# A change to a kernel

A Trainium2 kernel in raw Bass. Each change is traced through the code before it is run; then its result is given, and at the end why.

## The inputs

From the reference program:

~~~python
kernel_name = 'mk_adj_ffn_d1_adj_r2_c212f1'
_drawn_inputs = setup_inputs
def setup_inputs(seed: int=0):
    np.random.seed(seed)
    _w = jnp.asarray
    def _rec_inputs():
        import jax
        import jax.numpy as jnp
        _gk = jax.random.key(seed)
        x = -0.0005207 + 1.001 * jax.random.normal(jax.random.fold_in(_gk, 1), (16, 512, 128), jnp.float32)
        _a = jax.random.bernoulli(jax.random.fold_in(_gk, 2), 0.00390625, (16, 512, 512))
        _a = jnp.logical_or(_a, jnp.swapaxes(_a, -1, -2))
        _a = jnp.logical_or(_a, jnp.eye(512, dtype=bool))
        adj = _a.astype(jnp.int32)
        return (x, adj)
    x, adj = _rec_inputs()
    def _L0_gnn_setup():
        import jax, jax.numpy as jnp
        import numpy as np
        B, N, F_IN, F_OUT, H = (8, 512, 128, 128, 4)
        HD = F_OUT // H
        NEG_SLOPE = 0.2
        key = jax.random.key(seed)
        k1, k2, k3 = jax.random.split(key, 3)
        x = jax.random.normal(k1, (B, N, F_IN), dtype=jnp.float32)
        adj = jnp.ones((B, N, N), dtype=jnp.int32)
        W = jax.random.normal(k2, (F_IN, F_OUT), dtype=jnp.float32) / np.sqrt(F_IN)
        a = jax.random.normal(k3, (H, 2 * HD), dtype=jnp.float32) * np.sqrt(2.0 / (H + 2 * HD))
        return {'x': x, 'adj': adj, 'W': W, 'a': a}
    _L0_gnn_all = _L0_gnn_setup()
    _L0_gnn_in = {k: v for k, v in _L0_gnn_all.items() if k in ('W', 'a')}
    del _L0_gnn_all
    def _L0_ffn_setup():
        import jax, jax.numpy as jnp
        import numpy as np
        B, S, D, H, E, K = (8, 4096, 128, 512, 8, 2)
        key = jax.random.key(seed)
        ks = jax.random.split(key, 7)
        s_in = 1.0 / np.sqrt(D)
        s_hid = 1.0 / np.sqrt(H)
        return {'x': jax.random.normal(ks[0], (B, S, D), dtype=jnp.float32), 'Wg': jax.random.uniform(ks[1], (E, D), jnp.float32, -s_in, s_in), 'bg': jax.random.uniform(ks[2], (E,), jnp.float32, -s_in, s_in), 'W1': jax.random.uniform(ks[3], (E, H, D), jnp.float32, -s_in, s_in), 'b1': jax.random.uniform(ks[4], (E, H), jnp.float32, -s_in, s_in), 'W2': jax.random.uniform(ks[5], (E, D, H), jnp.float32, -s_hid, s_hid), 'b2': jax.random.uniform(ks[6], (E, D), jnp.float32, -s_hid, s_hid)}
    _L0_ffn_all = _L0_ffn_setup()
    _L0_ffn_in = {k: v for k, v in _L0_ffn_all.items() if k in ('Wg', 'bg', 'W1', 'b1', 'W2', 'b2')}
    del _L0_ffn_all
    return {'x': x, 'adj': adj, 'L0_gnn_W': _L0_gnn_in['W'], 'L0_gnn_a': _L0_gnn_in['a'], 'L0_ffn_Wg': _L0_ffn_in['Wg'], 'L0_ffn_bg': _L0_ffn_in['bg'], 'L0_ffn_W1': _L0_ffn_in['W1'], 'L0_ffn_b1': _L0_ffn_in['b1'], 'L0_ffn_W2': _L0_ffn_in['W2'], 'L0_ffn_b2': _L0_ffn_in['b2']}
def setup_inputs(seed=0):
    import zlib
    import numpy as np
    out = dict(_drawn_inputs(seed))
    spreads = {}
    factors = {'L0_ffn_b1': 4.41, 'L0_ffn_b2': 3.514}
    for name, (base, spread) in spreads.items():
        noise = np.random.default_rng([zlib.crc32(name.encode()), seed]).standard_normal(out[name].shape)
        drawn = base * np.exp(spread * noise) if base else spread * noise
        out[name] = jnp.asarray(drawn.astype(out[name].dtype))
    for name, factor in factors.items():
        out[name] = (out[name] * factor).astype(out[name].dtype)
    return out
~~~

## The kernel

This version passes the check below. Parts that the changes do not touch are left out, as marked.

~~~python
from contextlib import ExitStack
import concourse.bass as bass
from concourse import mybir
ALU = mybir.AluOpType
ACT = mybir.ActivationFunctionType
AX = mybir.AxisListType
F32 = mybir.dt.float32
BF16 = mybir.dt.bfloat16
FP16 = mybir.dt.float16
I32 = mybir.dt.int32
U16 = mybir.dt.uint16
U8 = mybir.dt.uint8
FP8 = mybir.dt.float8e4
P = 128
NB = 16
N = 512
D = 128
NT = N // P
H = 4
HD = D // H
E = 8
HID = 512
NC = HID // P
TOK = NB * N
TILES = TOK // P
EPS = 1e-5
SLOPE = 0.2
SHIFT = 60.0
VW = 2 * (HD + 1)
BLK = 256
BT = BLK // P
CAP = TOK + BLK
BLOCKS = 2 * TOK // BLK + E - 1
TAB = BLOCKS + 1
STEPS = 8
XS_ROWS = E * CAP + BLK
ROW = D + 2
XSCALE = 1024.0
C_ID, C_TRI, C_SEL, C_MASK, C_REV, C_BASE, C_TOK, C_IOTA, C_HALF, C_ONE = range(10)
_W = [P, P, H * P, H, E, E, TILES, TAB, NT, P]
_O = [sum(_W[:k]) for k in range(len(_W))]
NCONST = sum(_W)
# ... lines 43 to 45 left out
    def put(k, v):
        c[:, _O[k]:_O[k] + _W[k]] = v
# ... lines 48 to 61 left out
    def __init__(self, base, i=None, unroll=2):
        self.p, self.q = base % 2, base % 4
        if i is None:
            self.n, self.h, self.f = base, base // 2, base // 4
        else:
            self.n, self.h = i * unroll + base, i * (unroll // 2) + base // 2
            self.f = i * (unroll // 4) + base // 4
def ge(eng, sem, value):
    if isinstance(value, int) and value <= 0:
        return
    eng.wait_ge(sem, value)
def hold(eng, sem, value, turns):
    if isinstance(value, int) and value <= 0:
        return
    eng.wait_ge(sem, value)
    eng.sem_inc(turns, 1)
class Chain:
    def __init__(self, eng, sem, per, n):
        self.eng, self.sem, self.per, self.n, self.k = eng, sem, per, n, 0
    def did(self, ins):
        self.k += 1
        ins.then_inc(self.sem, 1)
    def now(self):
        return self.n * self.per + self.k
    def wait(self):
        self.eng.wait_ge(self.sem, self.now())
    def after(self, k):
        self.eng.wait_ge(self.sem, self.n * self.per + k)
SIGNS = H * NT
PAIRS = H // 2
EDGE = 0x8181
LN_STEPS, S_STEPS, MX_STEPS, ARG_STEPS, X_STEPS, ATT_STEPS, ROUTE_STEPS, PLACE_STEPS = 8, 5, 2, 6, 2, 4, 13, 10
def build(nc, x, adj, W, a, Wg, bg, W1, b1, W2, b2, const, out):
    with ExitStack() as ctx:
        def sb(name, shape, dt=F32):
            return ctx.enter_context(nc.sbuf_tensor(name, shape, dt))
        def ps(name, shape, dt=F32):
            return ctx.enter_context(nc.psum_tensor(name, shape, dt))
        def sem(name):
            return ctx.enter_context(nc.semaphore(name))
        xs = nc.dram_tensor("expert_rows", [XS_ROWS, ROW], F32, kind="Internal").ap()
        ybuf = nc.dram_tensor("expert_out", [2 * TOK, D], F32, kind="Internal").ap()
        cst = sb("cst", [P, NCONST])
        def C(k, rows=P):
            return cst[0:rows, _O[k]:_O[k] + _W[k]]
# ... lines 107 to 112 left out
        xr = sb("xr", [P, TILES, D])
        adji = sb("adji", [P, 2, NT, N], I32)
        edge = sb("edge", [P, 2, NT, N], U16)
        G = sb("G", [P, 2, H, NT, N], BF16)
# ... lines 117 to 132 left out
        V = sb("V", [P, 2, 2, NT, H, VW])
        V3 = sb("V3", [P, 2, NT, H, VW], BF16)
        T = sb("T", [P, NT, H, 2, HD + 1])
# ... lines 136 to 148 left out
        OH = sb("OH", [P, 2, NT, E])
        g2 = sb("g2", [P, NT, E])
        sel = sb("sel", [P, NT, E], BF16)
        dm = sb("dm", [P, NT])
        ed = sb("ed", [P, NT])
        den = sb("den", [P, NT])
        PR = sb("PR", [P, 2, TILES])
        pos = sb("pos", [P, NT, E])
        carry = sb("carry", [P, E])
        prod = sb("prod", [P, 2, NT, E])
        slotf = sb("slotf", [P, 2, NT])
        idx = sb("idx", [P, 2, 2, NT], I32)
        rowt = sb("rowt", [P, 2, NT, ROW])
        Wr = sb("Wr", [P, D])
        WT = sb("WT", [P, D])
# ... lines 164 to 186 left out
        tf = sb("tf", [P, 8, TAB])
        cube = sb("cube", [P, TAB, E])
        cnt = sb("cnt", [P, 6, E])
        cnti = sb("cnti", [P, 2, E], I32)
        tab = sb("tab", [P, 2, TAB], I32)
        padrow = sb("padrow", [P, BT, ROW])
        h32 = Gf[:, 0:2 * NC * BLK].rearrange("p (a c n) -> p a c n", a=2, c=NC)
        hp = G[:, :, :, :, :].rearrange("p a h t n -> p (a h t n)")[:, 4 * NC * BLK:8 * NC * BLK] \
            .bitcast(FP16).rearrange("p (a q c n) -> p a q c n", a=2, q=2, c=NC)
        xb = sb("xb", [P, 4, BT, ROW])
        xt = sb("xt", [P, 2, 2, BLK], FP16)
        ysb = sb("ysb", [P, 4, BT, D])
        bk = sb("bk", [P, 2, BT])
        bidx = sb("bidx", [P, 4, BT], I32)
        yin = adji[:, :, :, :].rearrange("p a t n -> p (a t n)").bitcast(F32) \
            .rearrange("p (b k t d) -> p b k t d", b=4, k=2, d=D)
        bank = [ps(f"bank{k}", [P, 512]) for k in range(8)]
        zb = [bank[0], bank[1], bank[0], bank[1]]
        Ob = [bank[2], bank[3]]
        TR = bank[4]
        HP = bank[5]
        GS = bank[6]
        MS = bank[7]
# ... lines 210 to 225 left out
        names = """ld_const ld_small ld_w1 ld_w2 ld_x0 ld_x1 ld_adj0 ld_adj1
# ... lines 227 to 231 left out
            ln2 rstd2 nb2_ready xn2_ready x2T_ready xn2T_ready gate_ready route_steps dm_ready place_steps ed_ready rank_ready
            hi_ready lo_ready scattered0 scattered1 tab_steps ends_ready tab_ready pads_ready
            ld_rows0 ld_rows1 ld_rows2 ld_rows3 bt_ready xt_ready up_ready hid_ready split_steps down_ready y_ready
            bidx_steps back0 back1 back2 back3 ld_y0 ld_y1 ld_y2 ld_y3 first_ready second_ready final_ready stored0 stored1 stored2 stored3 pool_turns dve_turns pe_turns"""
        S = {n: sem(n) for n in names.split()}
        ld_adj = [S["ld_adj0"], S["ld_adj1"]]
        scattered = [S["scattered0"], S["scattered1"]]
        ld_rows = [S[f"ld_rows{k}"] for k in range(4)]
        back = [S[f"back{k}"] for k in range(4)]
        ld_y = [S[f"ld_y{k}"] for k in range(4)]
        stored = [S[f"stored{k}"] for k in range(4)]
        xd = x.rearrange("b (t p) d -> p (b t) d", p=P)
        outd = out.rearrange("b (t p) d -> p (b t) d", p=P)
        adjd = adj.rearrange("b (t p) n -> b p t n", p=P)
        yd = ybuf.rearrange("(k t p) d -> p k t d", k=2, p=P)
        XSPLIT = 3 * NT
        SMALL = 8
        def slots(eng, body, ahead, behind):
            start = behind + 3
            pairs = (NB - ahead - start) // 2
            for s in range(-ahead, start):
                body(lambda k, s=s: Batch(s + k) if 0 <= s + k < NB else None)
            with eng.Fori(0, pairs) as i:
                for u in range(2):
                    body(lambda k, u=u: Batch(start + u + k, i))
            for s in range(start + 2 * pairs, NB + behind):
                body(lambda k, s=s: Batch(s + k) if 0 <= s + k < NB else None)
        def blocks(eng, body):
            for k in range(4):
                body(Batch(k))
            with eng.Fori(0, BLOCKS // 4 - 1) as i:
                for k in range(4):
                    body(Batch(4 + k, i, 4))
            for k in range(BLOCKS // 4 * 4, BLOCKS):
                body(Batch(k))
        def steps(eng, body):
            def fixed(s, first):
                at = lambda k: Batch(s + k) if 0 <= s + k < BLOCKS else None
                at.first = first
                return at
            def looped(u, i):
                at = lambda k: Batch(2 + u + k, i, STEPS)
                at.first = u == 0
                return at
            for s in range(-2, 2):
                body(fixed(s, s == -2))
            with eng.Fori(0, (BLOCKS - 4) // STEPS) as i:
                for u in range(STEPS):
                    body(looped(u, i))
            rest = 2 + (BLOCKS - 4) // STEPS * STEPS
            for s in range(rest, BLOCKS):
                body(fixed(s, s == rest))
        def pad_rows(eng, experts):
            eng.wait_ge(S["ends_ready"], 1)
            for e in experts:
                r = eng.value_load(cnti[0:1, 0, e:e + 1], min_val=e * CAP, max_val=e * CAP + TOK)
                eng.dma_start(xs[bass.ds(r, BLK), :].rearrange("(t p) w -> p t w", p=P), padrow[:, :, :]) \
                   .then_inc(S["pads_ready"], 16)
        block = ctx.enter_context(nc.Block())
        @block.sync
        def _(sp):
            sp.dma_start(cst[:, :], const).then_inc(S["ld_const"], 16)
            sp.dma_start(Wr[:, :], W).then_inc(S["ld_small"], 16)
            for k in range(2):
                for h in range(H):
                    lo = HD * (1 - k)
                    sp.dma_start(acol[HD * h:HD * (h + 1), k:k + 1],
                                 a[h:h + 1, lo:lo + HD].rearrange("h d -> d h")).then_inc(S["ld_small"], 16)
            sp.dma_start(Wgr[:, :], Wg).then_inc(S["ld_small"], 16)
            sp.dma_start(b1r[:, :], b1.rearrange("e (c p) -> (e c) p", p=P)).then_inc(S["ld_small"], 16)
            sp.dma_start(W1r, W1.rearrange("e (c p) d -> p (e c) d", p=P)).then_inc(S["ld_w1"], 16)
            sp.dma_start(W2r, W2.rearrange("e d h -> d e h")).then_inc(S["ld_w2"], 16)
            sp.dma_start(xr[:, 0:XSPLIT, :], xd[:, 0:XSPLIT, :]).then_inc(S["ld_x0"], 16)
            def load_adj(B):
                ge(sp, S["edge_ready"], B.n - 1)
                sp.dma_start(adji[:, B.p], adjd[bass.ds(B.n, 1)].rearrange("b p t n -> p (b t) n")) \
                  .then_inc(ld_adj[B.p], 16)
            load_adj(Batch(0))
            load_adj(Batch(1))
            sp.dma_start(xr[:, XSPLIT:TILES, :], xd[:, XSPLIT:TILES, :]).then_inc(S["ld_x1"], 16)
            with sp.Fori(0, (NB - 2) // 2) as i:
                load_adj(Batch(2, i))
                load_adj(Batch(3, i))
            pad_rows(sp, range(E // 2))
            sp.dma_start(xs[E * CAP:E * CAP + BLK, :].rearrange("(t p) w -> p t w", p=P), padrow[:, :, :]) \
              .then_inc(S["pads_ready"], 16)
            sp.wait_ge(S["tab_ready"], 1)
            sp.wait_ge(S["pads_ready"], 16 * (E + 1))
            sp.wait_ge(scattered[0], 16 * 2 * NT * NB // 2)
            sp.wait_ge(scattered[1], 16 * 2 * NT * NB // 2)
            def load_rows(B):
                ge(sp, S["bt_ready"], B.n - 3)
                ge(sp, S["bidx_steps"], B.n * 2 - 6)
                r = sp.value_load(tab[0:1, 0, bass.ds(B.n, 1)], min_val=0, max_val=E * CAP)
                sp.dma_start(xb[:, B.q], xs[bass.ds(r, BLK), :].rearrange("(t p) w -> p t w", p=P)) \
                  .then_inc(ld_rows[B.q], 16)
            blocks(sp, load_rows)
            for k in range(4):
                sp.wait_ge(back[k], 16 * BT * ((BLOCKS + 3 - k) // 4))
            def load_y(n, q, k):
                ge(sp, stored[k], q * 16)
                for c in range(2):
                    sp.dma_start(yin[:, k, c], yd[:, c, bass.ds(n * NT, NT), :]).then_inc(ld_y[k], 16)
            for k in range(4):
                load_y(k, 0, k)
            with sp.Fori(1, 4) as q:
                for k in range(4):
                    load_y(q * 4 + k, q, k)
            for k in range(4):
                sp.wait_ge(stored[k], 16 * 4)
        @block.gpsimd
        def _(pool):
            def rstd(name, mv, rs, B, ready, scale=1.0):
                hold(pool, ready, B.n * LN_STEPS + LN_STEPS, S["pool_turns"])
                c = Chain(pool, S[name], 2, B.n)
                c.did(pool.tensor_scalar(rs[:, :], mv[:, :, 1], scale ** -2, EPS * scale ** -2,
                                         ALU.mult, ALU.add))
                hold(pool, S[name], c.now(), S["pool_turns"])
                c.did(pool.tensor_tensor(rs[:, :], rs[:, :], C(C_HALF), ALU.pow))
            def rstd1(L):
                hold(pool, S["xn_ready"], L.n * NT, S["pool_turns"])
                hold(pool, S["nb1_ready"], L.n, S["pool_turns"])
                rstd("rstd1", mv1, rs1, L, S["ln1"])
            def rstd2(Q):
                hold(pool, S["xn2_ready"], Q.n * NT, S["pool_turns"])
                hold(pool, S["nb2_ready"], Q.n, S["pool_turns"])
                rstd("rstd2", mv2, rs2, Q, S["ln2"], XSCALE)
            def low_part(M):
                hold(pool, S["v_steps"], M.n * X_STEPS + X_STEPS, S["pool_turns"])
                hold(pool, S["o_ready"], (M.n - 1) * NT, S["pool_turns"])
                pool.tensor_tensor(V[:, M.p, 1].rearrange("p t h v -> p (t h v)"),
                                   V[:, M.p, 0].rearrange("p t h v -> p (t h v)"),
                                   Vhi[:, M.p, 0].rearrange("p t h v -> p (t h v)"), ALU.subtract) \
                    .then_inc(S["rest_ready"], 1)
            def scatter(Z, j):
                if j == 0:
                    hold(pool, S["place_steps"], Z.n * PLACE_STEPS + PLACE_STEPS, S["pool_turns"])
                    hold(pool, S["lo_ready"], Z.n + 1, S["pool_turns"])
                for k in range(2):
                    pool.indirect_dma_start(
                        xs, bass.IndirectOffsetOnAxis(ap=idx[:, Z.p, k, j:j + 1], axis=0),
                        rowt[:, Z.p, j, :], None).then_inc(scattered[Z.p], 16)
            def low_rows(Q):
                hold(pool, S["hi_ready"], Q.n + 1, S["pool_turns"])
                pool.tensor_tensor(rowt[:, Q.p, :, D // 2:D].bitcast(FP16), xn2[:, :, :],
                                   rowt[:, Q.p, :, 0:D // 2].bitcast(FP16), ALU.subtract) \
                    .then_inc(S["lo_ready"], 1)
            def add(R, half):
                hold(pool, S["att_steps"], R.n * ATT_STEPS + 2 * half + 2, S["pool_turns"])
                xh = xr[:, bass.ds(R.n * NT + 2 * half, 2), :]
                pool.tensor_tensor(xh, xh, att[:, 2 * half:2 * half + 2, :], ALU.add).then_inc(S["x1_ready"], 1)
            def body(at):
                p2, p0, m1, m2, m3, m4 = at(2), at(0), at(-1), at(-2), at(-3), at(-4)
# ... lines 385 to 404 left out
            pool.dma_start(b2b[:, :, :].rearrange("p e d -> p (e d)"),
                           b2.rearrange("e d -> (e d)").partition_broadcast(P)).then_inc(S["small_ready"], 16)
            pool.dma_start(bgb[:, :], bg.partition_broadcast(P)).then_inc(S["small_ready"], 16)
            slots(pool, body, 2, 4)
            def send(B):
                hold(pool, S["bidx_steps"], B.n * 2 + 2, S["pool_turns"])
                hold(pool, S["y_ready"], B.n + 1, S["pool_turns"])
                for t in range(BT):
                    pool.indirect_dma_start(
                        ybuf, bass.IndirectOffsetOnAxis(ap=bidx[:, B.q, t:t + 1], axis=0),
                        ysb[:, B.q, t, :], None, bounds_check=2 * TOK - 1, oob_is_err=False) \
                        .then_inc(back[B.q], 16)
            blocks(pool, send)
        @block.scalar
        def _(act):
            act.wait_ge(S["scale_ready"], 1)
            for u in range(2 * E):
                act.wait_ge(S["w_pe"], u + 1)
                dst = W1h[:, 0, u, :] if u < E else W2h[:, 0, u - E, :, :].rearrange("p c d -> p (c d)")
                act.activation(dst, bank[u % 4][:, :], ACT.Copy,
                               scale=sc[:, 3:4] if u < E else sc[:, 7:8]).then_inc(S["w_act"], 1)
            def sign(M, k):
                h = k // NT
                if k == 0:
                    ge(act, S["o_ready"], (M.n - 1) * NT)
                if k % NT == 0:
                    act.wait_ge(S["z_ready"], M.n * H + h + 1)
                for mt in (k % NT, k % NT + 1):
                    act.activation(Gs[:, M.p, h // 2, mt, :, h % 2], zb[h][:, :], ACT.Sign,
                                   bias=s2c[:, M.p, mt, h:h + 1]).then_inc(S["z_used"], 1)
            def normalise(dst, src, rs, nb, ready):
                for j in range(NT):
                    act.activation(dst[:, j, :], src[:, j, :], ACT.Identity, bias=nb[:, j:j + 1],
                                   scale=rs[:, j:j + 1]).then_inc(ready, 1)
            def normalised(L):
                act.wait_ge(S["nb1_ready"], L.n + 1)
                ge(act, S["xT_ready"], L.n)
                normalise(xn, xr[:, bass.ds(L.n * NT, NT), :], rs1, nb1, S["xn_ready"])
            def normalised2(Q):
                act.wait_ge(S["nb2_ready"], Q.n + 1)
                ge(act, S["x2T_ready"], Q.n)
                ge(act, S["lo_ready"], Q.n)
                normalise(xn2, xr[:, bass.ds(Q.n * NT, NT), :], rs2, nb2, S["xn2_ready"])
            def copy_xT(F):
                act.wait_ge(S["xT_ready"], F.n + 1)
                ge(act, S["h_ready"], F.n)
                act.activation(xnT[:, :], TR[:, :], ACT.Copy).then_inc(S["xnT_ready"], 1)
            def copy_x2T(Q):
                act.wait_ge(S["x2T_ready"], Q.n + 1)
                ge(act, S["gate_ready"], Q.n)
                act.activation(xn2T[:, :], TR[:, :], ACT.Copy).then_inc(S["xn2T_ready"], 1)
            def copy_rows(F):
                act.wait_ge(S["sT_ready"], F.n + 1)
                ge(act, S["z_ready"], (F.n - 1) * H)
                act.activation(rows[0:24, F.p, :], rowp, ACT.Copy).then_inc(S["rows_ready"], 1)
            def exponentials(M):
                act.wait_ge(S["arg_steps"], M.n * ARG_STEPS + ARG_STEPS)
                ge(act, S["t_steps"], (M.n - 1) * NT)
                act.activation(Ex[:, M.p], arg[:, :, :, :], ACT.Exp).then_inc(S["exp_ready"], 1)
            def weights(Z):
                act.wait_ge(S["dm_ready"], Z.n + 1)
                ge(act, S["place_steps"], Z.n * PLACE_STEPS - 4)
                act.activation(ed[:, :], dm[:, :], ACT.Exp).then_inc(S["ed_ready"], 1)
            def high_rows(Q):
                act.wait_ge(S["xn2_ready"], Q.n * NT + NT)
                ge(act, scattered[Q.p], Q.h * 16 * 2 * NT)
                act.activation(rowt[:, Q.p, :, 0:D // 2].bitcast(FP16), xn2[:, :, :], ACT.Copy) \
                   .then_inc(S["hi_ready"], 1)
# ... lines 473 to 501 left out
            def hidden(at):
                X, U = at(2), at(1)
                if X:
                    act.wait_ge(S["bt_ready"], X.n + 1)
                    ge(act, S["up_ready"], (X.n - 1) * NC)
                    act.activation(xt[:, X.p], XTp[X.p], ACT.Copy).then_inc(S["xt_ready"], 1)
                if U:
                    ge(act, S["split_steps"], (U.n - 1) * 2)
# ... lines 510 to 516 left out
            pad_rows(act, range(E // 2, E))
            act.wait_ge(S["tab_ready"], 1)
            steps(act, hidden)
            def first(n, q, k):
                act.wait_ge(ld_y[k], q * 32 + 32)
                for j in range(NT):
                    act.activation(yin[:, k, 0, j, :], yin[:, k, 0, j, :], ACT.Copy,
                                   scale=PR[:, 0, bass.ds(n * NT + j, 1)]).then_inc(S["first_ready"], 1)
            def store(n, k):
                act.wait_ge(S["final_ready"], n + 1)
                act.dma_start(outd[:, bass.ds(n * NT, NT), :], yin[:, k, 1]).then_inc(stored[k], 16)
            for k in range(4):
                first(k, 0, k)
                if k:
                    store(k - 1, k - 1)
            with act.Fori(1, 4) as q:
                for k in range(4):
                    first(q * 4 + k, q, k)
                    store(q * 4 + k - 1, (k - 1) % 4)
            store(15, 3)
        @block.vector
        def _(dve):
            dve.wait_ge(S["ld_const"], 16)
            for dst, src in ((identb, ident), (identh, ident), (trib, C(C_TRI)), (onesb, C(C_ONE)),
                             (selb, C(C_SEL))):
                dve.tensor_copy(dst[:, :], src).then_inc(S["const_ready"], 1)
            dve.memset(rows[:, :, :], 0.0).then_inc(S["const_ready"], 1)
            dve.tensor_copy(carry[:, :], C(C_BASE)).then_inc(S["const_ready"], 1)
            dve.memset(padrow[:, :, 0:D], 0.0).then_inc(S["const_ready"], 1)
            dve.memset(padrow[:, :, D:D + 1], float(2 * TOK)).then_inc(S["const_ready"], 1)
            dve.memset(padrow[:, :, D + 1:D + 2], 0.0).then_inc(S["const_ready"], 1)
            dve.wait_ge(S["const_ready"], 10)
            dve.wait_ge(S["ld_small"], 16 * (2 * H + 3))
            k = Chain(dve, S["prep_step"], 0, 0)
# ... lines 551 to 597 left out
            def stats(c, src, bs, mv, js):
                for j in js:
                    c.did(dve.bn_stats(bs[:, j, :], src[:, j, :]))
                hold(dve, c.sem, c.now(), S["dve_turns"])
                for j in js:
                    c.did(dve.bn_aggr(mv[:, j, :], bs[:, j, :]))
            def shift(nb, mv, rs, rstd_ready, nb_ready, used, B):
                dve.wait_ge(rstd_ready, B.n * 2 + 2)
                ge(dve, used, B.n * NT)
                dve.scalar_tensor_tensor(nb[:, :], mv[:, :, 0], -1.0, rs[:, :], ALU.mult, ALU.mult).then_inc(nb_ready, 1)
            def edges(M):
                dve.wait_ge(ld_adj[M.p], M.h * 16 + 16)
                ge(dve, S["o_ready"], (M.n - 1) * NT)
                dve.tensor_scalar(edge[:, M.p], adji[:, M.p], 0.0, float(EDGE), ALU.not_equal, ALU.mult) \
                   .then_inc(S["edge_ready"], 1)
            def mask(M, g):
                dve.wait_ge(S["z_used"], M.n * SIGNS + (g + 1) * 2 * NT)
                dve.wait_ge(S["edge_ready"], M.n + 1)
                w = Gw[:, M.p, g].rearrange("p t n -> p (t n)")
                dve.tensor_tensor(w, w, edge[:, M.p].rearrange("p t n -> p (t n)"), ALU.bitwise_and) \
                   .then_inc(S["g_ready"], 1)
            def scaled_sums(R, nt):
                dve.wait_ge(S["o_ready"], R.n * NT + nt + 1)
                if nt == 0:
                    dve.wait_ge(S["exp_ready"], R.n + 1)
                f = Ex[:, R.p, 2:4, nt, :].rearrange("p q h -> p h q").unsqueeze(3).to_broadcast([P, H, 2, HD + 1])
                dve.tensor_tensor(T[:, nt], Ob[nt % 2][:, 0:H * VW].rearrange("p (h q v) -> p h q v", q=2, v=HD + 1),
                                  f, ALU.mult).then_inc(S["t_steps"], 1)
            def residual(R, half):
                ts = slice(2 * half, 2 * half + 2)
                dve.wait_ge(S["t_steps"], R.n * NT + 2 * half + 2)
                dve.tensor_tensor(T[:, ts, :, 0, :], T[:, ts, :, 0, :], T[:, ts, :, 1, :], ALU.subtract) \
                   .then_inc(S["sum_ready"], 1)
# ... lines 631 to 641 left out
            def stats1(L, js):
                if isinstance(L.n, int):
                    dve.wait_ge(S["ld_x0"], 16)
                    if L.n * NT >= XSPLIT:
                        dve.wait_ge(S["ld_x1"], 16)
                c = Chain(dve, S["ln1"], LN_STEPS, L.n)
                c.k = 2 * js[0]
                if js[0] == 0:
                    hold(dve, S["nb1_ready"], L.n, S["dve_turns"])
                stats(c, xr[:, bass.ds(L.n * NT, NT), :], bs1, mv1, js)
            def stats2(R, half):
                c = Chain(dve, S["ln2"], LN_STEPS, R.n)
                c.k = 4 * half
                hold(dve, S["x1_ready"], R.n * 2 + half + 1, S["dve_turns"])
                if half == 0:
                    hold(dve, S["nb2_ready"], R.n, S["dve_turns"])
                stats(c, xr[:, bass.ds(R.n * NT, NT), :], bs2, mv2, [2 * half, 2 * half + 1])
            def shift1(L):
                shift(nb1, mv1, rs1, S["rstd1"], S["nb1_ready"], S["xn_ready"], L)
            def shift2(Q):
                shift(nb2, mv2, rs2, S["rstd2"], S["nb2_ready"], S["xn2_ready"], Q)
# ... lines 663 to 674 left out
            def largest(F):
                mc = Chain(dve, S["mx_steps"], MX_STEPS, F.n)
                dve.wait_ge(S["rows_ready"], F.n + 1)
                mc.did(dve.tensor_reduce(mx[:, :], mxT, AX.X, ALU.max))
            def diagonal(F):
                mc = Chain(dve, S["mx_steps"], MX_STEPS, F.n)
                mc.k = 1
                mc.wait()
                ge(dve, S["S_ready"], F.n)
                mc.did(dve.tensor_scalar(diag[:, :], C(C_ID, H)[:, 0:H], mx[:, 0:1], None, ALU.mult))
# ... lines 685 to 708 left out
            def third_part(M):
                dve.wait_ge(S["rest_ready"], M.n + 1)
                dve.tensor_tensor(V3[:, M.p].rearrange("p t h v -> p (t h v)"),
                                  V[:, M.p, 1].rearrange("p t h v -> p (t h v)"),
                                  Vhi[:, M.p, 1].rearrange("p t h v -> p (t h v)"), ALU.subtract) \
                   .then_inc(S["part3_ready"], 1)
# ... lines 715 to 743 left out
            def difference(Q):
                dve.wait_ge(S["route_steps"], Q.n * ROUTE_STEPS + 8)
                ge(dve, S["ed_ready"], Q.n)
                dve.tensor_tensor(dm[:, :], m01[:, 1, :], m01[:, 0, :], ALU.subtract).then_inc(S["dm_ready"], 1)
            def positions(Z):
                pc = Chain(dve, S["place_steps"], PLACE_STEPS, Z.n)
                dve.wait_ge(S["ed_ready"], Z.n + 1)
                pc.did(dve.tensor_scalar(den[:, :], ed[:, :], 1.0, None, ALU.add))
                dve.wait_ge(S["rank_ready"], Z.n + 1)
                pc.did(dve.tensor_tensor(pos[:, :, :], rkp, carry[:, :].unsqueeze(1).to_broadcast([P, NT, E]),
                                         ALU.add))
                pc.wait()
                pc.did(dve.tensor_tensor(carry[:, :], totp, carry[:, :], ALU.add))
                pc.did(dve.reciprocal(PR[:, 0, bass.ds(Z.n * NT, NT)], den[:, :]))
            def chosen(Z):
                pc = Chain(dve, S["place_steps"], PLACE_STEPS, Z.n)
                pc.k = 4
                pc.after(2)
                pc.did(dve.tensor_tensor(prod[:, :, :, :], OH[:, :, :, :],
                                         pos[:, :, :].unsqueeze(1).to_broadcast([P, 2, NT, E]), ALU.mult))
            def places(Z):
                pc = Chain(dve, S["place_steps"], PLACE_STEPS, Z.n)
                pc.k = 5
                pc.wait()
                pc.did(dve.tensor_tensor(PR[:, 1, bass.ds(Z.n * NT, NT)], ed[:, :],
                                         PR[:, 0, bass.ds(Z.n * NT, NT)], ALU.mult))
                pc.did(dve.tensor_reduce(slotf[:, :, :], prod[:, :, :, :], AX.X, ALU.add))
                ge(dve, scattered[Z.p], Z.h * 16 * 2 * NT)
                pc.did(dve.tensor_copy(rowt[:, Z.p, :, D + 1], v01[:, 0, :]))
                pc.did(dve.tensor_copy(rowt[:, Z.p, :, D], C(C_TOK)[:, bass.ds(Z.n * NT, NT)]))
            def indices(Z):
                pc = Chain(dve, S["place_steps"], PLACE_STEPS, Z.n)
                pc.k = 9
                pc.after(7)
                pc.did(dve.tensor_copy(idx[:, Z.p], slotf[:, :, :]))
# ... lines 779 to 863 left out
            t = Chain(dve, S["tab_steps"], 0, 0)
            dve.wait_ge(S["place_steps"], NB * PLACE_STEPS)
            def step(ins):
                t.did(ins)
                t.wait()
# ... lines 869 to 887 left out
            step(dve.scalar_tensor_tensor(tf[:, 4, :], tf[:, 2, :], float(BLK), tf[:, 3, :], ALU.mult, ALU.add))
            step(dve.tensor_scalar(tab[:, 0, :], tf[:, 4, :], float(E * CAP), None, ALU.min))
            step(dve.tensor_scalar(tab[:, 1, :], tf[:, 0, :], float(E - 1), None, ALU.min))
            step(dve.tensor_scalar(tf[:, 5, :], tf[:, 0, :], -1.0, float(E), ALU.mult, ALU.add))
            dve.sem_inc(S["tab_ready"], 1)
            def split(U):
                dve.wait_ge(S["hid_ready"], U.n * NC + NC)
                ge(dve, S["down_ready"], U.n - 1)
                c = Chain(dve, S["split_steps"], 2, U.n)
                c.did(dve.tensor_copy(hp[:, U.p, 0], h32[:, U.p]))
                c.wait()
                c.did(dve.tensor_tensor(hp[:, U.p, 1], h32[:, U.p], hp[:, U.p, 0], ALU.subtract))
            def work(at):
                X, U, Y = at(2), at(1), at(0)
                if U:
                    dve.wait_ge(ld_rows[U.q], U.f * 16 + 16)
                    ge(dve, back[U.q], U.f * 16 * BT)
                    c = Chain(dve, S["bidx_steps"], 2, U.n)
                    c.did(dve.tensor_scalar(bk[:, U.p, :], xb[:, U.q, :, D + 1], tf[:, 5, bass.ds(U.n, 1)],
                                            float(TOK), ALU.not_equal, ALU.mult))
                if U:
                    c.wait()
                    c.did(dve.tensor_tensor(bidx[:, U.q, :], bk[:, U.p, :], xb[:, U.q, :, D], ALU.add))
                    split(U)
                if Y:
                    ex = dve.value_load(tab[0:1, 1, bass.ds(Y.n, 1)], min_val=0, max_val=E - 1)
                    dve.wait_ge(S["down_ready"], Y.n + 1)
                    ge(dve, back[Y.q], Y.f * 16 * BT)
                    dve.scalar_tensor_tensor(ysb[:, Y.q], Yp[Y.p], sc[:, 11:12],
                                             b2b[:, bass.ds(ex, 1), :].to_broadcast([P, BT, D]),
                                             ALU.mult, ALU.add).then_inc(S["y_ready"], 1)
            steps(dve, work)
            def second(n, q, k):
                dve.wait_ge(ld_y[k], q * 32 + 32)
                for j in range(NT):
                    dve.scalar_tensor_tensor(yin[:, k, 1, j, :], yin[:, k, 1, j, :], PR[:, 1, bass.ds(n * NT + j, 1)],
                                             xr[:, bass.ds(n * NT + j, 1), :].rearrange("p a d -> p (a d)"),
                                             ALU.mult, ALU.add).then_inc(S["second_ready"], 1)
                dve.wait_ge(S["first_ready"], n * NT + NT)
                dve.wait_ge(S["second_ready"], n * NT + NT)
                yk = yin[:, k].rearrange("p c t d -> p c (t d)")
                dve.tensor_tensor(yk[:, 1], yk[:, 1], yk[:, 0], ALU.add).then_inc(S["final_ready"], 1)
            with dve.Fori(0, 4) as q:
                for k in range(4):
                    second(q * 4 + k, q, k)
        @block.tensor
        def _(pe):
            mm = pe.matmul
# ... lines 936 to 946 left out
            pe.wait_ge(S["prep_step"], 12)
            mm(bank[4][:, 256:259], C(C_ONE, 1), tf[0:1, 0, 0:3], start=True, stop=True).then_inc(S["prep_pe"], 1)
            for u in range(2 * E):
                ge(pe, S["w_dve"], u - 3)
# ... lines 951 to 955 left out
            pe.wait_ge(S["w_dve"], 2 * E)
            pe.wait_ge(S["const_ready"], 10)
            def broadcast(M, h):
                if h == 0:
                    pe.wait_ge(S["rows_ready"], M.n + 1)
                ge(pe, S["z_used"], (M.n - 1) * SIGNS + (3 + h) * NT)
                mm(zb[h][:, :], selb[:, h * P:(h + 1) * P], rows[:, M.p, :], start=True, stop=True) \
                    .then_inc(S["z_ready"], 1)
# ... lines 964 to 986 left out
            def transpose_rows(F):
                pe.wait_ge(S["xn_ready"], F.n * NT + NT)
                for j in range(NT):
                    last = pe.transpose(TR[:, j * P:(j + 1) * P], xn[:, j, :], ident)
                last.then_inc(S["xT_ready"], 1)
            def transpose_rows2(Q):
                pe.wait_ge(S["xn2_ready"], Q.n * NT + NT)
                for j in range(NT):
                    last = pe.transpose(TR[:, j * P:(j + 1) * P], xn2[:, j, :], ident)
                last.then_inc(S["x2T_ready"], 1)
            def products(F):
                pe.wait_ge(S["xnT_ready"], F.n + 1)
                ge(pe, S["v_steps"], F.n * X_STEPS)
                for j in range(NT):
                    mm(HP[:, j * P:(j + 1) * P], xnT[:, j * P:(j + 1) * P], Wr[:, :], start=True, stop=True)
                    last = mm(s12p[:, j, :], xnT[:, j * P:(j + 1) * P], Wa[:, :], start=True, stop=True)
                last.then_inc(S["h_ready"], 1)
            def gate(Q):
                pe.wait_ge(S["xn2T_ready"], Q.n + 1)
                for j in range(NT):
                    last = mm(gp[:, j, :], xn2T[:, j * P:(j + 1) * P], WgT[:, :], start=True, stop=True)
                last.then_inc(S["gate_ready"], 1)
            def transpose_s(F):
                pe.wait_ge(S["s_steps"], F.n * S_STEPS + S_STEPS)
                ge(pe, S["rows_ready"], F.n)
                for j in range(NT):
                    pe.transpose(rowp[:, j * P:(j + 1) * P],
                                        s3hi[:, j].rearrange("p q c -> p (q c)"), identb[:, :])
                pe.transpose(mxT, mxp[:, :], ident).then_inc(S["sT_ready"], 1)
            def maximum(F):
                pe.wait_ge(S["mx_steps"], F.n * MX_STEPS + MX_STEPS)
                mm(Sp, C(C_ONE, H), diag[:, :], start=True, stop=True).then_inc(S["S_ready"], 1)
# ... lines 1019 to 1107 left out
            def layers(at):
                X, U, Y = at(2), at(1), at(0)
# ... lines 1110 to 1130 left out
                        last.then_inc(S["up_ready"], 1)
                if Y:
                    pe.wait_ge(S["split_steps"], Y.n * 2 + 2)
                    ge(pe, S["y_ready"], Y.n - 1)
                    for c in range(NC):
                        w = [W2h[:, q, bass.ds(ey, 1), c, :].rearrange("p e d -> p (e d)") for q in range(2)]
                        for n, (hq, wq) in enumerate(((0, 0), (1, 0), (0, 1))):
# ... lines 1138 to 1141 left out
                    last.then_inc(S["down_ready"], 1)
            pe.wait_ge(S["tab_ready"], 1)
            steps(pe, layers)
_INS = ["x", "adj", "L0_gnn_W", "L0_gnn_a", "L0_ffn_Wg", "L0_ffn_bg", "L0_ffn_W1", "L0_ffn_b1", "L0_ffn_W2", "L0_ffn_b2"]
def kernel(**inputs):
# ... lines 1147 to 1151 left out
    for name in _INS:
# ... lines 1153 to 1157 left out
        args.append(nc.dram_tensor(f"in_{name}", arr.shape, mybir.dt.from_np(arr.dtype), kind="ExternalInput").ap())
    arrays["in_const"] = constants(np)
    args.append(nc.dram_tensor("in_const", (P, NCONST), F32, kind="ExternalInput").ap())
    args.append(nc.dram_tensor("out_0", (NB, N, D), F32, kind="ExternalOutput").ap())
# ... lines 1162 to 1165 left out
~~~

## The check

Each version is built for the chip and then run in the instruction-level simulator with its race detector on. The run must end, and the outputs must be finite and agree with the reference within bounds. A version can fail by a data race, a semaphore race, a deadlock, NaN or inf, wrong values, a read of memory that it has not written, or a refusal by the build. The simulator fills memory that was never written with NaN and refuses most reads of bytes that still belong to an earlier tile.

## Change 1, to the kernel above

~~~diff
--- before.py
+++ after.py
@@ -34,7 +34,7 @@
 TAB = BLOCKS + 1
 STEPS = 8
 XS_ROWS = E * CAP + BLK
-ROW = D + 2
+ROW = D + 4
 XSCALE = 1024.0
 C_ID, C_TRI, C_SEL, C_MASK, C_REV, C_BASE, C_TOK, C_IOTA, C_HALF, C_ONE = range(10)
 _W = [P, P, H * P, H, E, E, TILES, TAB, NT, P]
@@ -100,7 +100,6 @@
         def sem(name):
             return ctx.enter_context(nc.semaphore(name))
         xs = nc.dram_tensor("expert_rows", [XS_ROWS, ROW], F32, kind="Internal").ap()
-        ybuf = nc.dram_tensor("expert_out", [2 * TOK, D], F32, kind="Internal").ap()
         cst = sb("cst", [P, NCONST])
         def C(k, rows=P):
             return cst[0:rows, _O[k]:_O[k] + _W[k]]
@@ -152,7 +151,6 @@
         dm = sb("dm", [P, NT])
         ed = sb("ed", [P, NT])
         den = sb("den", [P, NT])
-        PR = sb("PR", [P, 2, TILES])
         pos = sb("pos", [P, NT, E])
         carry = sb("carry", [P, E])
         prod = sb("prod", [P, 2, NT, E])
@@ -188,7 +186,7 @@
         cube = sb("cube", [P, TAB, E])
         cnt = sb("cnt", [P, 6, E])
         cnti = sb("cnti", [P, 2, E], I32)
-        tab = sb("tab", [P, 2, TAB], I32)
+        tab = sb("tab", [P, 3, TAB], I32)
         padrow = sb("padrow", [P, BT, ROW])
         h32 = Gf[:, 0:2 * NC * BLK].rearrange("p (a c n) -> p a c n", a=2, c=NC)
         hp = G[:, :, :, :, :].rearrange("p a h t n -> p (a h t n)")[:, 4 * NC * BLK:8 * NC * BLK] \
@@ -196,10 +194,9 @@
         xb = sb("xb", [P, 4, BT, ROW])
         xt = sb("xt", [P, 2, 2, BLK], FP16)
         ysb = sb("ysb", [P, 4, BT, D])
-        bk = sb("bk", [P, 2, BT])
+        wk = sb("wk", [P, 2, 2, BT])
+        wt = sb("wt", [P, 4, BT])
         bidx = sb("bidx", [P, 4, BT], I32)
-        yin = adji[:, :, :, :].rearrange("p a t n -> p (a t n)").bitcast(F32) \
-            .rearrange("p (b k t d) -> p b k t d", b=4, k=2, d=D)
         bank = [ps(f"bank{k}", [P, 512]) for k in range(8)]
         zb = [bank[0], bank[1], bank[0], bank[1]]
         Ob = [bank[2], bank[3]]
@@ -232,18 +229,16 @@
             ln2 rstd2 nb2_ready xn2_ready x2T_ready xn2T_ready gate_ready route_steps dm_ready place_steps ed_ready rank_ready
             hi_ready lo_ready scattered0 scattered1 tab_steps ends_ready tab_ready pads_ready
             ld_rows0 ld_rows1 ld_rows2 ld_rows3 bt_ready xt_ready up_ready hid_ready split_steps down_ready y_ready
-            bidx_steps back0 back1 back2 back3 ld_y0 ld_y1 ld_y2 ld_y3 first_ready second_ready final_ready stored0 stored1 stored2 stored3 pool_turns dve_turns pe_turns"""
+            bidx_steps y_steps w_steps back0 back1 back2 back3 landed x1_stored pool_turns dve_turns pe_turns"""
         S = {n: sem(n) for n in names.split()}
         ld_adj = [S["ld_adj0"], S["ld_adj1"]]
         scattered = [S["scattered0"], S["scattered1"]]
         ld_rows = [S[f"ld_rows{k}"] for k in range(4)]
         back = [S[f"back{k}"] for k in range(4)]
-        ld_y = [S[f"ld_y{k}"] for k in range(4)]
-        stored = [S[f"stored{k}"] for k in range(4)]
         xd = x.rearrange("b (t p) d -> p (b t) d", p=P)
         outd = out.rearrange("b (t p) d -> p (b t) d", p=P)
+        outr = out.rearrange("b n d -> (b n) d")
         adjd = adj.rearrange("b (t p) n -> b p t n", p=P)
-        yd = ybuf.rearrange("(k t p) d -> p k t d", k=2, p=P)
         XSPLIT = 3 * NT
         SMALL = 8
         def slots(eng, body, ahead, behind):
@@ -309,9 +304,19 @@
             load_adj(Batch(0))
             load_adj(Batch(1))
             sp.dma_start(xr[:, XSPLIT:TILES, :], xd[:, XSPLIT:TILES, :]).then_inc(S["ld_x1"], 16)
-            with sp.Fori(0, (NB - 2) // 2) as i:
-                load_adj(Batch(2, i))
-                load_adj(Batch(3, i))
+            def store_x1(R):
+                sp.wait_ge(S["x1_ready"], R.n * 2 + 2)
+                sp.dma_start(outd[:, bass.ds(R.n * NT, NT), :], xr[:, bass.ds(R.n * NT, NT), :]) \
+                  .then_inc(S["x1_stored"], 16)
+            AHEAD = 6
+            for n in range(2, AHEAD):
+                load_adj(Batch(n))
+            with sp.Fori(0, (NB - AHEAD) // 2) as i:
+                for u in range(2):
+                    load_adj(Batch(AHEAD + u, i))
+                    store_x1(Batch(u, i))
+            for n in range(NB - AHEAD, NB):
+                store_x1(Batch(n))
             pad_rows(sp, range(E // 2))
             sp.dma_start(xs[E * CAP:E * CAP + BLK, :].rearrange("(t p) w -> p t w", p=P), padrow[:, :, :]) \
               .then_inc(S["pads_ready"], 16)
@@ -321,24 +326,28 @@
             sp.wait_ge(scattered[1], 16 * 2 * NT * NB // 2)
             def load_rows(B):
                 ge(sp, S["bt_ready"], B.n - 3)
-                ge(sp, S["bidx_steps"], B.n * 2 - 6)
+                ge(sp, S["w_steps"], (B.n - 3) * 3 - 1)
                 r = sp.value_load(tab[0:1, 0, bass.ds(B.n, 1)], min_val=0, max_val=E * CAP)
                 sp.dma_start(xb[:, B.q], xs[bass.ds(r, BLK), :].rearrange("(t p) w -> p t w", p=P)) \
                   .then_inc(ld_rows[B.q], 16)
-            blocks(sp, load_rows)
-            for k in range(4):
-                sp.wait_ge(back[k], 16 * BT * ((BLOCKS + 3 - k) // 4))
-            def load_y(n, q, k):
-                ge(sp, stored[k], q * 16)
-                for c in range(2):
-                    sp.dma_start(yin[:, k, c], yd[:, c, bass.ds(n * NT, NT), :]).then_inc(ld_y[k], 16)
-            for k in range(4):
-                load_y(k, 0, k)
-            with sp.Fori(1, 4) as q:
+            def announce(q, f):
+                sp.wait_ge(back[q], 16 * BT * (f + 1))
+                sp.sem_inc(S["landed"], 1)
+            LAG = 6
+            for n in range(8):
+                load_rows(Batch(n))
+                if n >= LAG:
+                    announce(n - LAG, 0)
+            with sp.Fori(0, BLOCKS // 4 - 2) as i:
                 for k in range(4):
-                    load_y(q * 4 + k, q, k)
-            for k in range(4):
-                sp.wait_ge(stored[k], 16 * 4)
+                    load_rows(Batch(8 + k, i, 4))
+                    announce((2 + k) % 4, i + (2 + k) // 4)
+            rest = 4 * (BLOCKS // 4)
+            for n in range(rest, BLOCKS):
+                load_rows(Batch(n))
+                announce((n - LAG) % 4, (n - LAG) // 4)
+            for n in range(BLOCKS - LAG, BLOCKS):
+                announce(n % 4, n // 4)
         @block.gpsimd
         def _(pool):
             def rstd(name, mv, rs, B, ready, scale=1.0):
@@ -407,13 +416,18 @@
             pool.dma_start(bgb[:, :], bg.partition_broadcast(P)).then_inc(S["small_ready"], 16)
             slots(pool, body, 2, 4)
             def send(B):
-                hold(pool, S["bidx_steps"], B.n * 2 + 2, S["pool_turns"])
+                first = pool.value_load(tab[0:1, 2, bass.ds(B.n, 1)], min_val=1, max_val=BLOCKS)
+                hold(pool, S["bidx_steps"], B.n + 1, S["pool_turns"])
                 hold(pool, S["y_ready"], B.n + 1, S["pool_turns"])
+                hold(pool, S["landed"], first, S["pool_turns"])
                 for t in range(BT):
                     pool.indirect_dma_start(
-                        ybuf, bass.IndirectOffsetOnAxis(ap=bidx[:, B.q, t:t + 1], axis=0),
-                        ysb[:, B.q, t, :], None, bounds_check=2 * TOK - 1, oob_is_err=False) \
+                        outr, bass.IndirectOffsetOnAxis(ap=bidx[:, B.q, t:t + 1], axis=0),
+                        ysb[:, B.q, t, :], None, bounds_check=TOK - 1, oob_is_err=False, compute_op=ALU.add) \
                         .then_inc(back[B.q], 16)
+            pool.sem_inc(S["landed"], 1)
+            pool.wait_ge(S["x1_stored"], 16 * NB)
+            pool.wait_ge(S["tab_ready"], 1)
             blocks(pool, send)
         @block.scalar
         def _(act):
@@ -517,23 +531,6 @@
             pad_rows(act, range(E // 2, E))
             act.wait_ge(S["tab_ready"], 1)
             steps(act, hidden)
-            def first(n, q, k):
-                act.wait_ge(ld_y[k], q * 32 + 32)
-                for j in range(NT):
-                    act.activation(yin[:, k, 0, j, :], yin[:, k, 0, j, :], ACT.Copy,
-                                   scale=PR[:, 0, bass.ds(n * NT + j, 1)]).then_inc(S["first_ready"], 1)
-            def store(n, k):
-                act.wait_ge(S["final_ready"], n + 1)
-                act.dma_start(outd[:, bass.ds(n * NT, NT), :], yin[:, k, 1]).then_inc(stored[k], 16)
-            for k in range(4):
-                first(k, 0, k)
-                if k:
-                    store(k - 1, k - 1)
-            with act.Fori(1, 4) as q:
-                for k in range(4):
-                    first(q * 4 + k, q, k)
-                    store(q * 4 + k - 1, (k - 1) % 4)
-            store(15, 3)
         @block.vector
         def _(dve):
             dve.wait_ge(S["ld_const"], 16)
@@ -543,8 +540,8 @@
             dve.memset(rows[:, :, :], 0.0).then_inc(S["const_ready"], 1)
             dve.tensor_copy(carry[:, :], C(C_BASE)).then_inc(S["const_ready"], 1)
             dve.memset(padrow[:, :, 0:D], 0.0).then_inc(S["const_ready"], 1)
-            dve.memset(padrow[:, :, D:D + 1], float(2 * TOK)).then_inc(S["const_ready"], 1)
-            dve.memset(padrow[:, :, D + 1:D + 2], 0.0).then_inc(S["const_ready"], 1)
+            dve.memset(padrow[:, :, D:D + 1], float(TOK)).then_inc(S["const_ready"], 1)
+            dve.memset(padrow[:, :, D + 1:ROW], 0.0).then_inc(S["const_ready"], 1)
             dve.wait_ge(S["const_ready"], 10)
             dve.wait_ge(S["ld_small"], 16 * (2 * H + 3))
             k = Chain(dve, S["prep_step"], 0, 0)
@@ -754,7 +751,8 @@
                                          ALU.add))
                 pc.wait()
                 pc.did(dve.tensor_tensor(carry[:, :], totp, carry[:, :], ALU.add))
-                pc.did(dve.reciprocal(PR[:, 0, bass.ds(Z.n * NT, NT)], den[:, :]))
+                ge(dve, scattered[Z.p], Z.h * 16 * 2 * NT)
+                pc.did(dve.reciprocal(rowt[:, Z.p, :, D + 2], den[:, :]))
             def chosen(Z):
                 pc = Chain(dve, S["place_steps"], PLACE_STEPS, Z.n)
                 pc.k = 4
@@ -765,10 +763,8 @@
                 pc = Chain(dve, S["place_steps"], PLACE_STEPS, Z.n)
                 pc.k = 5
                 pc.wait()
-                pc.did(dve.tensor_tensor(PR[:, 1, bass.ds(Z.n * NT, NT)], ed[:, :],
-                                         PR[:, 0, bass.ds(Z.n * NT, NT)], ALU.mult))
+                pc.did(dve.tensor_tensor(rowt[:, Z.p, :, D + 3], ed[:, :], rowt[:, Z.p, :, D + 2], ALU.mult))
                 pc.did(dve.tensor_reduce(slotf[:, :, :], prod[:, :, :, :], AX.X, ALU.add))
-                ge(dve, scattered[Z.p], Z.h * 16 * 2 * NT)
                 pc.did(dve.tensor_copy(rowt[:, Z.p, :, D + 1], v01[:, 0, :]))
                 pc.did(dve.tensor_copy(rowt[:, Z.p, :, D], C(C_TOK)[:, bass.ds(Z.n * NT, NT)]))
             def indices(Z):
@@ -888,6 +884,7 @@
             step(dve.scalar_tensor_tensor(tf[:, 4, :], tf[:, 2, :], float(BLK), tf[:, 3, :], ALU.mult, ALU.add))
             step(dve.tensor_scalar(tab[:, 0, :], tf[:, 4, :], float(E * CAP), None, ALU.min))
             step(dve.tensor_scalar(tab[:, 1, :], tf[:, 0, :], float(E - 1), None, ALU.min))
+            step(dve.tensor_scalar(tab[:, 2, :], tf[:, 1, :], 1.0, None, ALU.add))
             step(dve.tensor_scalar(tf[:, 5, :], tf[:, 0, :], -1.0, float(E), ALU.mult, ALU.add))
             dve.sem_inc(S["tab_ready"], 1)
             def split(U):
@@ -902,34 +899,28 @@
                 if U:
                     dve.wait_ge(ld_rows[U.q], U.f * 16 + 16)
                     ge(dve, back[U.q], U.f * 16 * BT)
-                    c = Chain(dve, S["bidx_steps"], 2, U.n)
-                    c.did(dve.tensor_scalar(bk[:, U.p, :], xb[:, U.q, :, D + 1], tf[:, 5, bass.ds(U.n, 1)],
-                                            float(TOK), ALU.not_equal, ALU.mult))
-                if U:
+                    dve.tensor_copy(bidx[:, U.q, :], xb[:, U.q, :, D]).then_inc(S["bidx_steps"], 1)
+                    c = Chain(dve, S["w_steps"], 3, U.n)
+                    here = tf[:, 5, bass.ds(U.n, 1)]
+                    c.did(dve.scalar_tensor_tensor(wk[:, U.p, 0, :], xb[:, U.q, :, D + 1], here, xb[:, U.q, :, D + 2],
+                                                   ALU.is_equal, ALU.mult))
+                    c.did(dve.scalar_tensor_tensor(wk[:, U.p, 1, :], xb[:, U.q, :, D + 1], here, xb[:, U.q, :, D + 3],
+                                                   ALU.not_equal, ALU.mult))
+                    split(U)
                     c.wait()
-                    c.did(dve.tensor_tensor(bidx[:, U.q, :], bk[:, U.p, :], xb[:, U.q, :, D], ALU.add))
-                    split(U)
+                    c.did(dve.tensor_tensor(wt[:, U.q, :], wk[:, U.p, 0, :], wk[:, U.p, 1, :], ALU.add))
                 if Y:
                     ex = dve.value_load(tab[0:1, 1, bass.ds(Y.n, 1)], min_val=0, max_val=E - 1)
                     dve.wait_ge(S["down_ready"], Y.n + 1)
                     ge(dve, back[Y.q], Y.f * 16 * BT)
                     dve.scalar_tensor_tensor(ysb[:, Y.q], Yp[Y.p], sc[:, 11:12],
                                              b2b[:, bass.ds(ex, 1), :].to_broadcast([P, BT, D]),
-                                             ALU.mult, ALU.add).then_inc(S["y_ready"], 1)
+                                             ALU.mult, ALU.add).then_inc(S["y_steps"], 1)
+                    dve.wait_ge(S["w_steps"], Y.n * 3 + 3)
+                    dve.wait_ge(S["y_steps"], Y.n + 1)
+                    dve.tensor_tensor(ysb[:, Y.q], ysb[:, Y.q], wt[:, Y.q, :].unsqueeze(2).to_broadcast([P, BT, D]),
+                                      ALU.mult).then_inc(S["y_ready"], 1)
             steps(dve, work)
-            def second(n, q, k):
-                dve.wait_ge(ld_y[k], q * 32 + 32)
-                for j in range(NT):
-                    dve.scalar_tensor_tensor(yin[:, k, 1, j, :], yin[:, k, 1, j, :], PR[:, 1, bass.ds(n * NT + j, 1)],
-                                             xr[:, bass.ds(n * NT + j, 1), :].rearrange("p a d -> p (a d)"),
-                                             ALU.mult, ALU.add).then_inc(S["second_ready"], 1)
-                dve.wait_ge(S["first_ready"], n * NT + NT)
-                dve.wait_ge(S["second_ready"], n * NT + NT)
-                yk = yin[:, k].rearrange("p c t d -> p c (t d)")
-                dve.tensor_tensor(yk[:, 1], yk[:, 1], yk[:, 0], ALU.add).then_inc(S["final_ready"], 1)
-            with dve.Fori(0, 4) as q:
-                for k in range(4):
-                    second(q * 4 + k, q, k)
         @block.tensor
         def _(pe):
             mm = pe.matmul
@@ -1131,7 +1122,7 @@
                         last.then_inc(S["up_ready"], 1)
                 if Y:
                     pe.wait_ge(S["split_steps"], Y.n * 2 + 2)
-                    ge(pe, S["y_ready"], Y.n - 1)
+                    ge(pe, S["y_steps"], Y.n - 1)
                     for c in range(NC):
                         w = [W2h[:, q, bass.ds(ey, 1), c, :].rearrange("p e d -> p (e d)") for q in range(2)]
                         for n, (hq, wq) in enumerate(((0, 0), (1, 0), (0, 1))):
~~~

### Trace

1. The diff, hunk by hunk.
- `ROW` goes from 130 to 132, widening `xs`, `rowt`, `padrow`, `xb`.
- `ybuf`, `PR`, `bk`, `yin`, `yd` go; `tab` gains row 2; `wk` [P,2,2,BT] and `wt` [P,4,BT] are new; `outr` is `out` as 8192 rows.
- Semaphores `ld_y*`, `stored*`, `first/second/final_ready` go; `y_steps`, `w_steps`, `landed`, `x1_stored` come.
- SP: `store_x1` copies `xr` into `out`, interleaved with `load_adj`.
- SP: `load_rows` waits on `w_steps`; `announce` turns `back[q]` into `landed`.
- Pool `send`: reads `tab[2]`, waits on `landed`, scatters with add into `outr`.
- ACT `first`/`store` and DVE `second` are removed.
- DVE: pad token is `TOK`; weights go to `rowt` columns D+2, D+3; the `scattered` wait moves into `positions`; `tab[2] = tf[1] + 1`; `work` is rewritten.
- PE: the down matmuls wait on `y_steps`.

The deciding contents of `tf[:, 1]` and the slot orders in each `body` are left out.

2. `store_x1`. It waits for `x1_ready >= R.n*2+2`; `add` increments once per half, so batch R is whole. The loop has 5 trips: `load_adj` for 6..15, `store_x1` for 0..9; the tail stores 10..15. Sixteen stores give `x1_stored` = 256 = `16 * NB`. Many DMAs share that semaphore, but the only wait is for the full total, which no partial sum meets. The pool's accumulates into `out` follow `pool.wait_ge(S["x1_stored"], 16 * NB)`.

3. Can SP's interleave block? `load_adj(6)` needs `edge_ready >= 5`, that is `edges(4)`, needing only `adj(4)`, already issued. `store_x1(0)` needs the attention of batch 0, which needs adjacency loads already issued up to 6. In trip i=4 `store_x1(9)` follows `load_adj(15)`. The slot window reaches from `at(2)` to `at(-5)`; work for batch R depends on `adj` of at most a few batches ahead, and six are issued. No cycle shows.

4. `rowt` columns D+2, D+3. `positions` writes D+2 after `ge(dve, scattered[Z.p], Z.h*128)`; each batch issues NT×2 = 8 scatters of 16, 128 per batch, matching. `places` runs with `pc.k = 5; pc.wait()`, at value Z.n*10+5, so the reciprocal (step 4) is complete before the product reads it. The removed wait in `places` is covered since `positions` precedes it on DVE by the chain counts 1..4 then 6..9. The scatter waits for `place_steps` = Z.n*10+10, covering all writes. The count stays 10. Moving the wait earlier needs the scatters of Z−2 to finish without `positions(Z)`; `scatter(Z-2)` itself holds on `place_steps` of Z−2 and `lo_ready`, and `high_rows` already waits on the same count earlier in a batch's life.

5. Pads. `padrow` columns 129..131 are zeroed, column 128 is 8192. `bounds_check=TOK - 1` = 8191 drops those rows with `oob_is_err=False`. Their weights are 0 times finite values. `const_ready` still totals 10.

6. Reuse of `xb`. For block B=4, slot 0 last held block 0. The wait is `w_steps >= (4-3)*3-1 = 2`: both `wk` products of block 0 are complete. For B=40 it is 110 = 36·3+2, block 36. Question: the new `tensor_copy(bidx, xb[..., D])` also reads the slot but increments `bidx_steps`, and SP no longer waits on `bidx_steps`. The copy is issued on DVE immediately before the two `wk` products. The Trainium skill, "PSUM — Partial Sum Buffer", states that the VectorE queue is strict FIFO; its VectorE page warns of stale same-engine read-after-write. Here the copy only reads `xb`, and it passes the datapath before the later instruction whose completion raises `w_steps`. A strict detector could still decline that inference; this stays a possible race, noted for the ranking.

7. `wk` and `wt` on DVE. `wk[U.p]` is rewritten at U+2; its reader, the `wt` add of U, is waited on by `w_steps >= Y.n*3+3` when Y = U, one step earlier. `c.wait()` at U.n*3+2 precedes the add. `wt[U.q]` is rewritten at U+4; its reader, the scaling of Y = U, increments `y_ready`, which `send` holds on, and `ge(dve, back[U.q], U.f*32)` follows that send. `bidx` is closed by the same `back` wait. The in-place scaling waits on `y_steps >= Y.n+1`. PE rewrites `Yp[Y.p]` after `y_steps >= Y.n-1`, the read by block Y−2. Operands are all SBUF from partition 0.

8. `landed` counts. BLOCKS = 64+7 = 71. Announces: blocks 0,1; loop of 15 trips covers loads 8..67 and blocks 2..61 (i=0,k=0: q=2,f=0; i=14,k=3: q=1,f=15, block 61); loads 68..70 announce 62..64; tail 65..70. With the pool's increment, `landed` = 1 + blocks landed in order. `first = tf[1]+1`; if `tf[1]` is the first block s of the block's expert, `send` waits for blocks 0..s−1. Within one expert each token appears once, so concurrent accumulates hit distinct rows, which the Trainium skill, "DMA: Bandwidth & Descriptors", requires.

9. Deadlock through the lag? `send(B)` with s = B needs `announce(B-1)`, issued after `load_rows(B+5)`. That load waits for `w_steps >= (B+2)*3-1`, the `wk` products of U = B+1, and `bt_ready >= B+2`, transposes of block B+1. DVE does U = B+1 in the step with Y = B, first waiting on `back` of block B−3 only. Block B+1 was loaded earlier. Earlier loads and announces need less. No cycle.

10. Is `announce`'s wait on `back[q]` met by one set of increments? `announce(n)` waits for 32·(f+1). Block n+4 adds to the same semaphore; its send needs `y_ready` of n+4, after DVE's own wait on `back[q]` at 32·(f+1), so the sends of n+4 come only after that count. But SP's wait sits after `load_rows(n+6)`, and nothing makes `send(n+4)` follow it unless an expert begins between. The value is then only passed later; the DVE wait proves the count came from block n alone. The increments are ordered, so the threshold is unambiguous.

11. `landed` itself has two incrementers. `pool.sem_inc(S["landed"], 1)` comes before any send, and SP's first increment follows `back[0] >= 32`, which follows the pool's sends. Ordered. The wait for 1 is met by the pool's own increment.

12. End of run. SP's last announces wait for every `back`, so the output has landed. Space: `PR` is freed and the widened rows add under 200 bytes a partition. Accumulating DMA from GpSimd is the stated path.

13. Weighing. No certain fault appears. The riskiest new access is the scatter-add into `outr`: same-expert blocks are in flight unordered on one DRAM tensor, safe only by distinct indices, and cross-expert order rests on `hold(pool, S["landed"], first, ...)`. A detector that tracks indirect writes coarsely would have seen the old unordered `ybuf` scatters similarly, though that closes nothing; the closing line is the `landed` hold with distinct tokens per expert. Next comes the `bidx` copy of step 6, closed by FIFO order ahead of `w_steps`. A pass is the forecast, with a data race the likeliest failure.

Verdict before the run: it passes the check (chance of passing: 62 in 100).

### Result

The version passed the check. It also gave the right result on a Trainium2 chip.

## Why change 1 passed

A near version failed with a data race:

~~~text
RaceCondition: Single-core race (core 0)
WRITE(wk) without proper synchronization with prior op READ(wk) which is DVE instruction #1216, but this WRITE is only synchronized with DVE instructions through #1214.
Prior Instruction I-5526 : DVE TensorTensor wait:S[w_steps]>=2 out=[dt.float32@wt_set:[[8, 128], [1, 2]]] in=[dt.float32@wk_set:[[4, 128], [1, 2]], dt.float32@wk_set+2:[[4, 128], [1, 2]]] op=AluOpType.add  update:S[w_steps]++1
[cut]
~~~

From that version to this one:

~~~diff
--- before.py
+++ after.py
@@ -195,5 +195,5 @@
         xt = sb("xt", [P, 2, 2, BLK], FP16)
         ysb = sb("ysb", [P, 4, BT, D])
-        wk = sb("wk", [P, 2, BT])
+        wk = sb("wk", [P, 2, 2, BT])
         wt = sb("wt", [P, 4, BT])
         bidx = sb("bidx", [P, 4, BT], I32)
@@ -903,11 +903,11 @@
                     c = Chain(dve, S["w_steps"], 3, U.n)
                     here = tf[:, 5, bass.ds(U.n, 1)]
-                    c.did(dve.scalar_tensor_tensor(wk[:, 0, :], xb[:, U.q, :, D + 1], here, xb[:, U.q, :, D + 2],
+                    c.did(dve.scalar_tensor_tensor(wk[:, U.p, 0, :], xb[:, U.q, :, D + 1], here, xb[:, U.q, :, D + 2],
                                                    ALU.is_equal, ALU.mult))
-                    c.did(dve.scalar_tensor_tensor(wk[:, 1, :], xb[:, U.q, :, D + 1], here, xb[:, U.q, :, D + 3],
+                    c.did(dve.scalar_tensor_tensor(wk[:, U.p, 1, :], xb[:, U.q, :, D + 1], here, xb[:, U.q, :, D + 3],
                                                    ALU.not_equal, ALU.mult))
                     split(U)
                     c.wait()
-                    c.did(dve.tensor_tensor(wt[:, U.q, :], wk[:, 0, :], wk[:, 1, :], ALU.add))
+                    c.did(dve.tensor_tensor(wt[:, U.q, :], wk[:, U.p, 0, :], wk[:, U.p, 1, :], ALU.add))
                 if Y:
                     ex = dve.value_load(tab[0:1, 1, bass.ds(Y.n, 1)], min_val=0, max_val=E - 1)
~~~

The new scratch `wk` is written, read and rewritten on the vector engine alone, and is the place the near version broke. There `wk` had one slot. In step s the `wt` add of U = s+1 reads it. The two products of U = s+2 overwrite it one step later; step s = -1 has no Y part, so the add of block 0 is followed by no wait that covers it before the products of block 1 overwrite `wk`. The message names this pair: a WRITE(wk) against I-5526, the add with `wait:S[w_steps]>=2`, which is block 0.

The rule comes from the message: on the vector engine a write after a read needs a wait or an explicit drain covering that read. With `wk[:, U.p, ...]`, block U+2 reuses the slot of block U. In the step before, where Y = U, `dve.wait_ge(S["w_steps"], Y.n * 3 + 3)` is met by that add: for block 0 the value is 3, before block 2 writes slot 0.

The Trainium skill, "VectorE: DVE Perf Modes", measures only read-after-write as unsafe, so the message is stricter than that page; the near version on a chip is not run. This version gave the right result on the chip.

The trace in hindsight. The forecast was right. Step 7 decided it, naming the parity slot and the `w_steps >= Y.n*3+3` wait, though step 13 did not rank `wk` among the risks.

Step 12 is true but incomplete in "widened rows add under 200 bytes a partition": two extra columns add 64 (`rowt`), 16 (`padrow`) and 64 (`xb`) bytes, `tab` row 2 adds 288, `wk` and `wt` 64, less 16 for `bk`; the columns alone are 144, so the words hold for the rows but omit `tab`. Freed `PR` is 512 bytes, so the total still shrinks.

Step 3 is false in "needing only `adj(4)`": `edges(4)` also waits for `o_ready >= 3 * NT`, the attention of batches 0 to 2, whose adjacency loads were already issued. Step 7's "Operands are all SBUF" holds for `wk` and `wt`, but the instruction that first writes `ysb` also reads `Yp[Y.p]`, which the tensor engine writes and so lies in PSUM.

Steps 3, 4 and 8 rested on left-out lines (`body` orders, `tf[:, 1]`). The pass settles step 6's `bidx` copy and the scatter-add for the checker.

To carry over. When a change adds scratch that one engine writes, reads and rewrites each loop trip, find the semaphore wait that covers the last read before the rewrite; the race detector refused a single slot without one, and a parity slot let an existing later wait cover it.
